# A change to a kernel

A Trainium2 kernel in Tile. Each change is traced through the code before it is run; then its result is given, and at the end why.

## The inputs

From the reference program:

~~~python
kernel_name = 'mk_xattn_seq_d2_seqx_r4_f3f353'
~~~

The reference program's inputs, by name, type and shape:

~~~text
x: float32 [8, 100, 512]
ctx_2048: float32 [8, 361, 512]
L0_xattn_w_q: float32 [512, 512]
L0_xattn_w_k: float32 [512, 512]
L0_xattn_w_v: float32 [512, 512]
L0_xattn_w_o: float32 [512, 512]
L0_xattn_alpha: float32 []
L1_xattn_ln1_scale: float32 [512]
L1_xattn_ln1_offset: float32 [512]
L1_xattn_wq1: float32 [512, 2048]
L1_xattn_bq1: float32 [2048]
L1_xattn_wk1: float32 [512, 2048]
L1_xattn_bk1: float32 [2048]
L1_xattn_wv1: float32 [512, 2048]
L1_xattn_bv1: float32 [2048]
L1_xattn_wo1: float32 [2048, 512]
L1_xattn_bo1: float32 [512]
L1_xattn_bias_k1: float32 [1, 1, 16, 128]
L1_xattn_bias_v1: float32 [1, 1, 16, 128]
L1_xattn_ln2_scale: float32 [512]
L1_xattn_ln2_offset: float32 [512]
L1_xattn_wq2: float32 [512, 2048]
L1_xattn_bq2: float32 [2048]
L1_xattn_wk2: float32 [512, 2048]
L1_xattn_bk2: float32 [2048]
L1_xattn_wv2: float32 [512, 2048]
L1_xattn_bv2: float32 [2048]
L1_xattn_wo2: float32 [2048, 512]
L1_xattn_bo2: float32 [512]
L1_xattn_bias_k2: float32 [1, 1, 16, 128]
L1_xattn_bias_v2: float32 [1, 1, 16, 128]
L1_xattn_ln_mlp_scale: float32 [512]
L1_xattn_ln_mlp_offset: float32 [512]
L1_xattn_w_fc1: float32 [512, 2048]
L1_xattn_b_fc1: float32 [2048]
L1_xattn_w_fc2: float32 [2048, 512]
L1_xattn_b_fc2: float32 [512]
~~~

## The kernel

This version passes the check below.

~~~python
import math
from contextlib import ExitStack
import concourse.bass as bass
import concourse.tile as tile
from concourse import mybir
from concourse.masks import make_identity
from concourse._compat import with_exitstack
F32 = mybir.dt.float32
AF = mybir.ActivationFunctionType
ALU = mybir.AluOpType
AX = mybir.AxisListType
PSUM = bass.MemoryType.PSUM
DRAM = bass.MemoryType.DRAM
B, L, S, D = 8, 100, 361, 512
H, K, F = 16, 128, 2048
P = 128
DT = D // P
S1 = S + 1
TS = S - 2 * P
QB = 2
NQ = QB * L
R = H * L
NG = 3
HEADS = ((0, 6), (6, 12), (12, 16))
ROWS = ((0, 576), (576, 1088), (1088, 1600))
PAIRS = ((64, 320), (576, 832), (1088, 1344))
WHOLE = ((0, 5), (5, 10), (10, 16))
LONE = 64
GWIDTH = 576
KH = 181
B11, B21, B22, T1, T2, T3, T4 = range(7)
LN_EPS = 1e-5
W_SLOTS, V_SLOTS, C_SLOTS, P_SLOTS = 6, 2, 3, 5
class Ring:
    def __init__(self, pool, shape, tag, slots, fill):
        self.pool, self.shape, self.tag, self.slots, self.fill = pool, shape, tag, slots, fill
        self.order, self.left, self.tiles, self.next = [], {}, {}, 0
    def plan(self, key):
        if key not in self.left:
            self.order.append(key)
            self.left[key] = 0
        self.left[key] += 1
    def issue(self):
        while self.next < len(self.order):
            if self.next >= self.slots and self.left[self.order[self.next - self.slots]]:
                return
            key = self.order[self.next]
            name = "_".join(map(str, key))
            self.tiles[key] = self.pool.tile(self.shape, F32, tag=self.tag, name=name)
            self.fill(key, self.tiles[key])
            self.next += 1
    def used(self, key):
        self.left[key] -= 1
        if not self.left[key]:
            del self.tiles[key]
@with_exitstack
def two_cross_attentions(ctx: ExitStack, tc: tile.TileContext, a: dict, out: bass.AP):
    nc = tc.nc
    const = ctx.enter_context(tc.tile_pool(name="const", bufs=1))
    wpool = ctx.enter_context(tc.tile_pool(name="w", bufs=W_SLOTS))
    vpool = ctx.enter_context(tc.tile_pool(name="v", bufs=V_SLOTS))
    cpool = ctx.enter_context(tc.tile_pool(name="c", bufs=C_SLOTS))
    opool = ctx.enter_context(tc.tile_pool(name="o", bufs=1))
    work = ctx.enter_context(tc.tile_pool(name="work", bufs=2))
    small = ctx.enter_context(tc.tile_pool(name="small", bufs=6))
    dram = ctx.enter_context(tc.tile_pool(name="scratch", bufs=1, space=DRAM))
    ps_s = ctx.enter_context(tc.tile_pool(name="ps_s", bufs=3, space=PSUM))
    ps_t = ctx.enter_context(tc.tile_pool(name="ps_t", bufs=2, space=PSUM))
    ps_mm = ctx.enter_context(tc.tile_pool(name="ps_mm", bufs=3, space=PSUM))
    def psum(pool, shape, name):
        return pool.tile(shape, F32, tag=pool.name, name=name)
    cTd = [dram.tile([P, 7 * 2 * KH], F32, tag=f"cTd{b}", name=f"cTd{b}") for b in range(B)]
    wkd = {}
    for l in range(2):
        for p in range(H // 2):
            wkd[l, p] = dram.tile([P, 2 * D], F32, tag=f"wkd{l}_{p}", name=f"wkd{l}_{p}")
    sbd, pbd = {}, {}
    for l in range(2):
        for b in range(B):
            sbd[l, b] = dram.tile([1, R], F32, tag=f"sbd{l}_{b}", name=f"sbd{l}_{b}")
            pbd[l, b] = dram.tile([1, R], F32, tag=f"pbd{l}_{b}", name=f"pbd{l}_{b}")
    def rows_of(ap):
        return ap.rearrange("(c p) n -> p c n", p=P)
    def fill_w(key, t):
        kind = key[0]
        if kind in ("wq", "wqe", "wkr", "wv"):
            l, p = key[1], key[-1]
            name = {"wq": "wq", "wqe": "wq", "wkr": "wk", "wv": "wv"}[kind]
            src = rows_of(a[f"L1_xattn_{name}{l + 1}"][:, p * 2 * K : (p + 1) * 2 * K])
        elif kind == "wkT":
            if key[2] == 0:
                return
            nc.sync.dma_start(out=t, in_=wkd[key[1], key[3]])
            return
        elif kind == "wo":
            l, _, c, half = key[1:]
            src = a[f"L1_xattn_wo{l + 1}"][half * 1024 : (half + 1) * 1024, c * P : (c + 1) * P]
            src = src.rearrange("(h p) n -> p h n", p=P)
        elif kind == "f1":
            src = rows_of(a["L1_xattn_w_fc1"][:, key[2] * 256 : (key[2] + 1) * 256])
        elif kind == "f2":
            c, half = key[2:]
            src = a["L1_xattn_w_fc2"][half * 1024 : (half + 1) * 1024, c * P : (c + 1) * P]
            src = src.rearrange("(h p) n -> p h n", p=P)
        else:
            return
        nc.sync.dma_start(out=t.rearrange("p (c n) -> p c n", c=src.shape[1]), in_=src)
    def fill_ctx(key, t):
        src = a["ctx_2048"][key[2]]
        nc.sync.dma_start(out=t[:, :2, :], in_=src[: 2 * P].rearrange("(c p) n -> p c n", p=P))
        nc.sync.dma_start(out=t[:TS, 2, :], in_=src[2 * P :])
    def fill_cT(key, t):
        if key[1] >= 0:
            nc.sync.dma_start(out=t.rearrange("p u c s -> p (u c s)"), in_=cTd[key[2]])
    rings = {
        "ctx": Ring(cpool, [P, 3, D], "ctx", C_SLOTS, fill_ctx),
        "cT": Ring(cpool, [P, 7, 2, KH], "cT", C_SLOTS, fill_cT),
        "w": Ring(wpool, [P, 1024], "w", W_SLOTS, fill_w),
        "v": Ring(vpool, [P, 1024], "v", V_SLOTS, fill_w),
    }
    def w4(key):
        return rings["w"].tiles[key].rearrange("p (c n) -> p c n", c=DT)
    def w8(key):
        return rings["w"].tiles[key].rearrange("p (h n) -> p h n", h=8)
    def w2(key):
        return rings["w"].tiles[key].rearrange("p (h n) -> p h n", h=2)
    units = []
    def unit(fn, *keys):
        return fn, keys
    def emit():
        for _, keys in units:
            for ring, key in keys:
                rings[ring].plan(key)
        for ring in rings.values():
            ring.issue()
        for fn, keys in units:
            fn()
            for ring, key in keys:
                rings[ring].used(key)
                rings[ring].issue()
    Z = const.tile([P, DT, QB, R], F32, tag="Z", name="Z")
    zf = Z.rearrange("p c b r -> p (c b r)")
    def carve(i):
        return zf[:, i * 2048 : (i + 1) * 2048].rearrange("p (c n) -> p c n", c=DT)
    wq0, wk0, wqk, wv0, wo0, woT = (carve(i) for i in range(6))
    qT0 = zf[:, :3200].rearrange("p (c n) -> p c n", c=DT)
    wvo = carve(2)
    q0s = zf[:, 8192 : 8192 + 1600].rearrange("p (c n) -> p c n", c=2)
    xs = [const.tile([L, D], F32, tag=f"x{b}", name=f"x{b}") for b in range(B)]
    for c in range(DT):
        rows = slice(c * P, (c + 1) * P)
        nc.sync.dma_start(out=wq0[:, c, :], in_=a["L0_xattn_w_q"][rows])
        nc.scalar.dma_start(out=wk0[:, c, :], in_=a["L0_xattn_w_k"][rows])
    for b in range(B):
        (nc.sync, nc.scalar)[b % 2].dma_start(out=xs[b], in_=a["x"][b])
    ident = const.tile([P, P], F32, tag="ident", name="ident")
    make_identity(nc, ident)
    alpha = const.tile([P, 1], F32, tag="alpha", name="alpha")
    nc.scalar.dma_start(out=alpha, in_=a["L0_xattn_alpha"].partition_broadcast(P))
    VA = ("bq1", "bk1", "bias_k1", "bv1", "bias_v1", "b_fc1")
    VC = ("bq2", "bk2", "bias_k2", "bv2", "bias_v2")
    VB = ("ln1_scale", "ln1_offset", "ln2_scale", "ln2_offset", "ln_mlp_scale", "ln_mlp_offset")
    VB += ("bo1", "bo2", "b_fc2")
    def rows_tile(names, n, i):
        t = zf[: len(names) * n, 12288 + i * P : 12288 + (i + 1) * P]
        for i, v in enumerate(names):
            v = a["L1_xattn_" + v]
            v = v.rearrange("o t h k -> (o t h) k") if len(v.shape) == 4 else v.rearrange("(h k) -> h k", k=P)
            nc.scalar.dma_start(out=t[i * n : (i + 1) * n, :], in_=v)
        return t
    rows_a = rows_tile(VA, H, 0)
    rows_c = rows_tile(VC, H, 1)
    rows_b = rows_tile(VB, DT, 2)
    vecs = const.tile([P, len(VA) + len(VC), H], F32, tag="vecs", name="vecs")
    vec_b = const.tile([P, len(VB), DT], F32, tag="vec_b", name="vec_b")
    vec = {v: vecs[:, i, :] for i, v in enumerate(VA + VC)}
    dv = const.tile([P, 2, H], F32, tag="dv", name="dv")
    dq = const.tile([P, 2, H], F32, tag="dq", name="dq")
    ones = const.tile([P, 1], F32, tag="ones", name="ones")
    nc.gpsimd.memset(ones, 1.0)
    E = const.tile([P, 2, DT, H], F32, tag="E", name="E")
    e0 = const.tile([H, 2], F32, tag="e0", name="e0")
    half = const.tile([L, 1], F32, tag="half", name="half")
    nc.gpsimd.memset(half, -0.5)
    mv = const.tile([L, B, 2], F32, tag="mv", name="mv")
    rstd = const.tile([L, B], F32, tag="rstd", name="rstd")
    ps_ = [const.tile([P, 3 * P], F32, tag=f"p{i}", name=f"p{i}") for i in range(P_SLOTS)]
    for t in ps_:
        nc.gpsimd.memset(t[:, S:], 0.0)
    def vectors():
        for names, t, n, dst in (
            (VA, rows_a, H, vecs[:, : len(VA), :]),
            (VC, rows_c, H, vecs[:, len(VA) :, :]),
            (VB, rows_b, DT, vec_b),
        ):
            m = len(names) * n
            pv = psum(ps_mm, [P, m], "pv")
            nc.tensor.transpose(pv, t, ident[:m, :m])
            nc.vector.tensor_copy(dst.rearrange("p n h -> p (n h)"), pv)
        for l in range(2):
            n = l + 1
            nc.vector.tensor_tensor(dv[:, l, :], vec[f"bias_v{n}"], vec[f"bv{n}"], ALU.subtract)
            nc.vector.tensor_tensor(dq[:, l, :], vec[f"bias_k{n}"], vec[f"bk{n}"], ALU.subtract)
            nc.vector.tensor_tensor(dq[:, l, :], dq[:, l, :], vec[f"bq{n}"], ALU.mult)
            pe = psum(ps_mm, [H, 1], f"pe{l}")
            nc.tensor.matmul(pe, dq[:, l, :], ones, start=True, stop=True)
            nc.vector.tensor_scalar(e0[:, l : l + 1], pe, 1.0 / math.sqrt(K), None, ALU.mult)
    count = [0]
    evacs = [0]
    def evacuate(dst, src):
        evacs[0] += 1
        if evacs[0] % 2:
            nc.vector.tensor_copy(dst, src)
        else:
            nc.scalar.copy(dst, src)
    def bias_score(i, rows, nsb):
        nc.gpsimd.tensor_copy(ps_[i % P_SLOTS][:rows, S:S1], nsb)
    def exps(i, sc, rows, n, nsb):
        p = ps_[i % P_SLOTS]
        nm = small.tile([P, 1], F32, tag="nm", name=f"nm_{i}")
        den = small.tile([P, 1], F32, tag="den", name=f"den_{i}")
        nc.vector.tensor_scalar(
            p[:rows, :S], sc[:rows, :S], -1.0, nsb, ALU.mult, ALU.min, accum_out=nm[:rows]
        )
        nc.scalar.activation(
            p[:rows, :n], p[:rows, :n], AF.Exp, bias=nm[:rows], scale=-1.0, accum_out=den[:rows]
        )
        return den
    def normalise(i, den, rows, n):
        p = ps_[i % P_SLOTS]
        rden = small.tile([P, 1], F32, tag="rden", name=f"rden_{i}")
        nc.vector.reciprocal(rden[:rows], den[:rows])
        nc.gpsimd.tensor_scalar(p[:rows, :n], p[:rows, :n], rden[:rows], 1.0, ALU.mult, ALU.mult)
    def transposed(i, rows, dst):
        p = ps_[i % P_SLOTS]
        pt = psum(ps_t, [P, 3, P], f"ppt_{i}")
        for k in range(3):
            nc.tensor.transpose(pt[:, k, :rows], p[:rows, k * P : (k + 1) * P], ident[:rows, :rows])
        evacuate(dst, pt[:, :, :rows])
    def ln_stats(b):
        st = small.tile([L, 6], F32, tag="stats", name=f"stats_{b}")
        nc.vector.bn_stats(st, xs[b])
        nc.vector.bn_aggr(mv[:, b, :], st)
        var = small.tile([L, 1], F32, tag="var", name=f"var_{b}")
        nc.vector.tensor_scalar(var, mv[:, b, 1:2], LN_EPS, None, ALU.add)
        nc.gpsimd.tensor_tensor(rstd[:, b : b + 1], var, half, ALU.pow)
    xT = opool.tile([P, DT, B * L], F32, tag="o", name="xT")
    def first():
        nc.scalar.dma_start(out=wv0, in_=rows_of(a["L0_xattn_w_v"]))
        nc.scalar.dma_start(out=wo0, in_=rows_of(a["L0_xattn_w_o"]))
        pqk = [psum(ps_mm if m < 3 else ps_s, [P, D], f"pqk_{m}") for m in range(DT)]
        for c in range(DT):
            for m in range(DT):
                nc.tensor.matmul(
                    pqk[m], wq0[:, c, m * P : (m + 1) * P], wk0[:, c, :], start=(c == 0), stop=(c == DT - 1)
                )
        for m in range(DT):
            nc.scalar.mul(wqk[:, m, :], pqk[m], 1.0 / math.sqrt(D))
        for c in range(DT):
            for hf in range(2):
                pt = psum(ps_t, [P, 4 * L], f"px_{c}_{hf}")
                for n in range(4):
                    nc.tensor.transpose(
                        pt[:, n * L : (n + 1) * L], xs[4 * hf + n][:, c * P : (c + 1) * P], ident[:L, :L]
                    )
                nc.vector.tensor_copy(xT[:, c, hf * 4 * L : (hf + 1) * 4 * L], pt)
        vectors()
        for m in range(DT):
            for hf in range(2):
                cols = slice(hf * 4 * L, (hf + 1) * 4 * L)
                ps = psum(ps_mm, [P, 4 * L], f"pq0_{m}_{hf}")
                for c in range(DT):
                    nc.tensor.matmul(
                        ps, wqk[:, c, m * P : (m + 1) * P], xT[:, c, cols], start=(c == 0), stop=(c == DT - 1)
                    )
                nc.vector.tensor_copy(qT0[:, m, cols], ps)
        for c in range(DT):
            ps = psum(ps_mm, [P, D], f"pwoT_{c}")
            for r in range(DT):
                nc.tensor.transpose(ps[:, r * P : (r + 1) * P], wo0[:, r, c * P : (c + 1) * P], ident)
            nc.scalar.copy(woT[:, c, :], ps)
        nc.gpsimd.tensor_tensor(q0s, qT0[:, :2, :], qT0[:, 2:, :], ALU.add)
        for m in range(DT):
            ps = psum(ps_mm, [P, D], f"pvo_{m}")
            for c in range(DT):
                nc.tensor.matmul(
                    ps, wv0[:, c, m * P : (m + 1) * P], woT[:, c, :], start=(c == 0), stop=(c == DT - 1)
                )
            nc.scalar.copy(wvo[:, m, :], ps)
    def ctx_transposed(b):
        ct, cx = rings["cT"].tiles["cT", -1, b], rings["ctx"].tiles["ctx", -1, b]
        nc.gpsimd.memset(ct[:, B22, :, KH - 1 :], 0.0)
        nc.gpsimd.memset(ct[:, T3, :, KH - 1 :], 0.0)
        for c in (2, 3, 0, 1):
            ps = psum(ps_mm, [P, S], f"pcT_{b}_{c}")
            for t in range(3):
                w = TS if t == 2 else P
                nc.tensor.transpose(ps[:, t * P : t * P + w], cx[:w, t, c * P : (c + 1) * P], ident[:w, :w])
            left, right, n = ps[:, :KH], ps[:, KH:], S - KH
            if c >= 2:
                nc.scalar.copy(ct[:, B21, c - 2, :], left)
                nc.scalar.copy(ct[:, B22, c - 2, :n], right)
            else:
                nc.scalar.copy(ct[:, B11, c, :], left)
                nc.vector.tensor_tensor(ct[:, T3, c, :n], right, ct[:, B22, c, :n], ALU.subtract)
        nc.vector.tensor_tensor(ct[:, T2], ct[:, B11], ct[:, T3], ALU.subtract)
        nc.vector.tensor_tensor(ct[:, T1], ct[:, B22], ct[:, T2], ALU.subtract)
        nc.vector.tensor_tensor(ct[:, T4], ct[:, B21], ct[:, T2], ALU.subtract)
        nc.sync.dma_start(out=cTd[b], in_=ct.rearrange("p u c s -> p (u c s)"))
    def plain_scores(sc, ct, q1, q2, q12):
        rows = q1.shape[2]
        for off, blocks in ((0, ((q1, B11), (q2, B21))), (KH, ((q1, T3), (q12, B22)))):
            n = 0
            for q, blk in blocks:
                for c in range(2):
                    nc.tensor.matmul(
                        sc[:rows, off : off + KH], q[:, c, :], ct[:, blk, c, :], start=(n == 0), stop=(n == 3)
                    )
                    n += 1
    den0 = {}
    def l0_scores(b):
        i = count[0]
        count[0] += 1
        ct = rings["cT"].tiles["cT", -1, b]
        sc = psum(ps_s, [P, 2 * KH], f"sc0_{b}")
        cols = slice(b * L, (b + 1) * L)
        plain_scores(sc, ct, qT0[:, :2, cols], qT0[:, 2:, cols], q0s[:, :, cols])
        den0[b] = i, exps(i, sc, L, S, None)
    def l0_out(b):
        i, den = den0.pop(b)
        normalise(i, den, L, S)
        cx = rings["ctx"].tiles["ctx", -1, b]
        pT = work.tile([P, 3, GWIDTH], F32, tag="pT", name=f"pT0_{b}")
        transposed(i, L, pT[:, :, :L])
        xc = work.tile([P, DT, L], F32, tag="h", name=f"xc_{b}")
        ps = psum(ps_mm, [P, DT, L], f"pxc_{b}")
        for c in range(DT):
            for t in range(3):
                w = TS if t == 2 else P
                nc.tensor.matmul(
                    ps[:, c, :], cx[:w, t, c * P : (c + 1) * P], pT[:w, t, :L], start=(t == 0), stop=(t == 2)
                )
        nc.scalar.copy(xc, ps)
        ps = psum(ps_mm, [L, D], f"pd0_{b}")
        for c in range(DT):
            nc.tensor.matmul(ps, xc[:, c, :], wvo[:, c, :], start=(c == 0), stop=(c == DT - 1))
        nc.vector.scalar_tensor_tensor(xs[b], ps, alpha[:L], xs[b], ALU.mult, ALU.add)
        ln_stats(b)
    def key0(kind, b):
        return kind, (kind, -1, b)
    def layer0_units(aside):
        res = [unit(first)]
        res.append(unit(lambda: ctx_transposed(0), key0("ctx", 0), key0("cT", 0)))
        for b in range(B):
            res.append(unit(lambda b=b: l0_scores(b), key0("cT", b)))
            if b + 1 < B:
                res.append(unit(lambda b=b: ctx_transposed(b + 1), key0("ctx", b + 1), key0("cT", b + 1)))
            res.append(unit(lambda b=b: l0_out(b), key0("ctx", b)))
            res += aside[2 * b : 2 * b + 2]
        return res
    hTs = {}
    def normed(n, q, c):
        if c == 0:
            if n < 2:
                hTs[n, q] = work.tile([P, DT, NQ], F32, tag="hT", name=f"hT_{n}_{q}", bufs=1)
            elif q % 2 == 0:
                t = cpool.tile([P, 7 * 2 * KH], F32, tag="cT", name=f"hT_{n}_{q}")
                t = t[:, : DT * 2 * NQ].rearrange("p (c n) -> p c n", c=DT)
                for i in range(2):
                    hTs[n, q + i] = t[:, :, i * NQ : (i + 1) * NQ]
                hTs["mlp", q // 2] = t
            for j in range(QB):
                b = q * QB + j
                h = work.tile([L, D], F32, tag="h", name=f"h_{n}_{b}")
                nc.vector.tensor_scalar(
                    h, xs[b], mv[:, b, 0:1], rstd[:, b : b + 1], ALU.subtract, ALU.mult
                )
                hTs["rows", j] = h
        pt = psum(ps_t, [P, NQ], f"ph_{n}_{q}_{c}")
        for j in range(QB):
            nc.tensor.transpose(
                pt[:, j * L : (j + 1) * L], hTs["rows", j][:, c * P : (c + 1) * P], ident[:L, :L]
            )
        nc.vector.tensor_scalar(
            hTs[n, q][:, c, :], pt, vec_b[:, 2 * n, c : c + 1], vec_b[:, 2 * n + 1, c : c + 1], ALU.mult, ALU.add
        )
    def bias_keys(l, p):
        w = w4(("wqe", l, p))
        tmp = w4(("tmp", l, p))
        n = l + 1
        cols = slice(p * 2 * K, (p + 1) * 2 * K)
        dk = work.tile([P, 2, 2 * K], F32, tag="h", name=f"dk_{l}_{p}")
        nc.sync.dma_start(
            out=dk[:, 0, :],
            in_=a[f"L1_xattn_bias_k{n}"].rearrange("o t h k -> (o t h k)")[cols].partition_broadcast(P),
        )
        nc.sync.dma_start(out=dk[:, 1, :], in_=a[f"L1_xattn_bk{n}"][cols].partition_broadcast(P))
        nc.gpsimd.tensor_tensor(dk[:, 0, :], dk[:, 0, :], dk[:, 1, :], ALU.subtract)
        for c in range(DT):
            nc.gpsimd.tensor_tensor(tmp[:, c, :], w[:, c, :], dk[:, 0, :], ALU.mult)
        e = small.tile([P, DT, 2], F32, tag="e", name=f"e_{l}_{p}", bufs=2)
        nc.vector.tensor_reduce(e, tmp.rearrange("p c (h k) -> p c h k", h=2), AX.X, ALU.add)
        nc.vector.tensor_scalar(E[:, l, :, 2 * p : 2 * p + 2], e, 1.0 / math.sqrt(K), None, ALU.mult)
    nsbs = {}
    def bias_scores(l, q):
        hT = hTs[l, q]
        ps = psum(ps_mm, [H, NQ], f"psb_{l}_{q}")
        for c in range(DT):
            nc.tensor.matmul(ps, E[:, l, c, :], hT[:, c, :], start=(c == 0), stop=(c == DT - 1))
        sT = work.tile([H, NQ], F32, tag="sT", name=f"sT_{l}_{q}", bufs=1)
        nc.vector.tensor_scalar(sT, ps, e0[:, l : l + 1], -1.0, ALU.add, ALU.mult)
        nsb = work.tile([P, QB, 13], F32, tag="nsb", name=f"nsb_{l}_{q}")
        for j in range(QB):
            d = sbd[l, q * QB + j]
            nc.sync.dma_start(
                out=d.rearrange("o (h t) -> (o h) t", h=H), in_=sT[:, j * L : (j + 1) * L]
            )
            d = d.rearrange("o r -> (o r)")
            with nc.allow_non_contiguous_dma(reason="one number per partition"):
                nc.sync.dma_start(out=nsb[:LONE, j, 0:1], in_=d[:LONE].rearrange("(t p) -> p t", p=LONE))
                nc.sync.dma_start(out=nsb[:, j, 1:], in_=d[LONE:].rearrange("(t p) -> p t", p=P))
        nsbs[l, q] = nsb
    def wk_transposed(l, p):
        raw, wkT = w4(("wkr", l, p)), w2(("wkT", l, 0, p))
        for j in range(2):
            pt = psum(ps_t, [P, D], f"pwk_{l}_{p}_{j}")
            for c in range(DT):
                nc.tensor.transpose(pt[:, c * P : (c + 1) * P], raw[:, c, j * K : (j + 1) * K], ident)
            evacuate(wkT[:, j, :], pt)
        nc.sync.dma_start(out=wkd[l, p], in_=rings["w"].tiles["wkT", l, 0, p])
    qs = {}
    def queries(l, q, h):
        w = w4(("wq", l, q, h // 2))
        ps = psum(ps_mm, [P, NQ], f"pq_{l}_{q}_{h}")
        for c in range(DT):
            nc.tensor.matmul(
                ps,
                w[:, c, (h % 2) * K : (h % 2 + 1) * K],
                hTs[l, q][:, c, :],
                start=(c == 0),
                stop=(c == DT - 1),
            )
        qs[h] = work.tile([P, NQ], F32, tag="q", name=f"q_{l}_{q}_{h}", bufs=3)
        nc.vector.tensor_scalar(
            qs[h], ps, vec[f"bq{l + 1}"][:, h : h + 1], 1.0 / math.sqrt(K), ALU.add, ALU.mult
        )
    def wide_queries(l, q, h):
        w = w2(("wkT", l, q, h // 2))
        for c2 in range(2):
            ps = psum(ps_mm, [P, 2, NQ], f"pqw_{l}_{q}_{h}_{c2}")
            for c in range(2):
                cc = 2 * c2 + c
                nc.tensor.matmul(
                    ps[:, c, :], w[:, h % 2, cc * P : (cc + 1) * P], qs[h], start=True, stop=True
                )
            evacuate(
                Z[:, 2 * c2 : 2 * c2 + 2, :, h * L : (h + 1) * L],
                ps.rearrange("p c (b t) -> p c b t", b=QB),
            )
    pTs, dens, sums = {}, {}, {}
    def lone_tile(l, q, j):
        i = count[0]
        count[0] += 1
        nsb = nsbs[l, q][:LONE, j, 0:1]
        bias_score(i, LONE, nsb)
        both = work.tile([P, 2, LONE], F32, tag="sums", name=f"both_{l}_{q}_{j}")
        nc.gpsimd.tensor_tensor(both, Z[:, :2, j, :LONE], Z[:, 2:, j, :LONE], ALU.add)
        sc = psum(ps_s, [P, 2 * KH], f"sc_{l}_{q}_{j}")
        plain_scores(sc, rings["cT"].tiles["cT", l, q * QB + j], Z[:, :2, j, :LONE], Z[:, 2:, j, :LONE], both)
        dens[l, q, j, 0] = i, exps(i, sc, LONE, S1, nsb), LONE
    def pair_sums(l, q, j, r):
        a1, a2 = Z[:, :, j, r : r + P], Z[:, :, j, r + P : r + 2 * P]
        t = work.tile([P, 3, 2, P], F32, tag="sums", name=f"sums_{l}_{q}_{j}_{r}")
        nc.gpsimd.tensor_tensor(t[:, 0], a2[:, :2, :], a2[:, 2:, :], ALU.add)
        nc.gpsimd.tensor_tensor(t[:, 1], t[:, 0], a1[:, :2, :], ALU.subtract)
        nc.gpsimd.tensor_tensor(t[:, 2], a1[:, 2:, :], t[:, 1], ALU.subtract)
        nc.gpsimd.tensor_tensor(a2[:, :2, :], a2[:, :2, :], a1[:, :2, :], ALU.subtract)
        sums[l, q, j, r] = {
            "A11": a1[:, :2, :], "A12": a1[:, 2:, :], "A22": a2[:, 2:, :],
            "S1": t[:, 0], "S2": t[:, 1], "S3": a2[:, :2, :], "S4": t[:, 2],
        }
    state = {}
    def product(ps, a, blk, first):
        st = state["now"]
        for c in range(2):
            nc.tensor.matmul(
                ps[:, :KH],
                st["a"][a][:, c, :],
                st["ct"][:, blk, c, :],
                start=(first and c == 0),
                stop=(c == 1),
                skip_group_check=not first,
            )
    def pair_part(l, q, j, r, part):
        key = l, q, j, r
        if part == 0:
            st = {"a": sums.pop(key), "ct": rings["cT"].tiles["cT", l, q * QB + j]}
            state[key] = st
            k = (r - LONE) // P + 1
            st["nsb"] = [nsbs[l, q][:, j, k + n : k + n + 1] for n in range(2)]
            st["i"] = [count[0], count[0] + 1]
            count[0] += 2
            st["p"] = [ps_[i % P_SLOTS] for i in st["i"]]
        st = state["now"] = state[key]
        p, n = st["p"], S - KH
        if part == 0:
            st["x"] = psum(ps_s, [P, KH], f"sx_{l}_{q}_{j}_{r}")
            product(st["x"], "A11", B11, True)
            nc.scalar.copy(p[0][:, :KH], st["x"])
            st["z"] = psum(ps_s, [P, KH], f"sz_{l}_{q}_{j}_{r}")
            product(st["z"], "S1", T1, True)
            nc.scalar.copy(p[1][:, KH:S], st["z"][:, :n])
        elif part == 1:
            product(st["x"], "S2", T2, False)
            nc.scalar.copy(p[0][:, KH:S], st["x"][:, :n])
            product(st["z"], "S4", B22, False)
            for m in range(2):
                nc.gpsimd.tensor_scalar(p[m][:, S:S1], st["nsb"][m], -1.0, 1.0, ALU.mult, ALU.mult)
            nc.vector.tensor_tensor(p[0][:, KH:S], st["z"][:, :n], p[0][:, KH:S], ALU.add)
        elif part == 2:
            product(st["x"], "S3", T3, False)
            y = psum(ps_s, [P, KH], f"sy_{l}_{q}_{j}_{r}")
            product(y, "A12", B21, True)
            nc.vector.tensor_tensor(p[1][:, KH:S], st["x"][:, :n], p[1][:, KH:S], ALU.add)
            nc.vector.tensor_tensor(p[0][:, :KH], y, p[0][:, :KH], ALU.add)
            pair_exps(key, 0)
        else:
            product(st["x"], "A22", T4, False)
            nc.scalar.copy(p[1][:, :KH], st["x"])
            pair_exps(key, 1)
    def pair_exps(key, m):
        l, q, j, r = key
        st = state[key]
        p, i = st["p"][m], st["i"][m]
        nm = small.tile([P, 1], F32, tag="nm", name=f"nm_{i}")
        den = small.tile([P, 1], F32, tag="den", name=f"den_{i}")
        nc.vector.tensor_reduce(nm, p[:, :S1], AX.X, ALU.max, negate=True)
        nc.scalar.activation(p[:, :S1], p[:, :S1], AF.Exp, bias=nm, accum_out=den)
        dens[l, q, j, r + m * P] = i, den, P
    def row_tile_normed(l, q, j, r):
        i, den, rows = dens[l, q, j, r]
        normalise(i, den, rows, S1)
    def row_tile_transposed(l, q, g, j, r):
        i, _, rows = dens.pop((l, q, j, r))
        r0, r1 = ROWS[g]
        if r == r0:
            pTs[l, q, g, j] = work.tile([P, 3, GWIDTH], F32, tag="pT", name=f"pT_{l}_{q}_{g}_{j}")
        transposed(i, rows, pTs[l, q, g, j][:, :, r - r0 : r - r0 + rows])
        if r + rows == r1:
            b = q * QB + j
            nc.sync.dma_start(out=pbd[l, b][:, r0:r1], in_=pTs[l, q, g, j][TS : TS + 1, 2, : r1 - r0])
    def mixed(l, q, g, j, c, r0, r1):
        cx = rings["ctx"].tiles["ctx", l, q * QB + j]
        ps = psum(ps_mm, [P, r1 - r0], f"pc_{l}_{q}_{g}_{j}_{c}_{r0}")
        pT = pTs[l, q, g, j][:, :, r0 - ROWS[g][0] : r1 - ROWS[g][0]]
        for k in range(3):
            w = TS if k == 2 else P
            nc.tensor.matmul(ps, cx[:w, k, c * P : (c + 1) * P], pT[:w, k, :], start=(k == 0), stop=(k == 2))
        evacuate(Z[:, c, j, r0:r1], ps)
    oTs, pbs = {}, {}
    def bias_probs(l, q, g):
        h0, h1 = WHOLE[g]
        t = work.tile([P, QB, 600], F32, tag="pb", name=f"pb_{l}_{q}_{g}", bufs=1)
        for j in range(QB):
            src = pbd[l, q * QB + j].rearrange("o r -> (o r)")[h0 * L : h1 * L]
            nc.sync.dma_start(out=t[:, j, : (h1 - h0) * L], in_=src.partition_broadcast(P))
        pbs[l, q] = t, h0
    def head_out(l, q, h):
        if (l, q) not in oTs:
            oTs[l, q] = opool.tile([P, H, NQ], F32, tag="o", name=f"oT_{l}_{q}")
        w = rings["v"].tiles["wv", l, q, h // 2].rearrange("p (c n) -> p c n", c=DT)
        t, h0 = pbs[l, q]
        add = t[:, :, (h - h0) * L : (h - h0 + 1) * L]
        nc.gpsimd.tensor_scalar(add, add, dv[:, l, h : h + 1], 1.0, ALU.mult, ALU.mult)
        ps = psum(ps_mm, [P, NQ], f"po_{l}_{q}_{h}")
        for c in range(DT):
            nc.tensor.matmul(
                ps,
                w[:, c, (h % 2) * K : (h % 2 + 1) * K],
                Z[:, c, :, h * L : (h + 1) * L],
                start=(c == 0),
                stop=(c == DT - 1),
            )
        nc.vector.scalar_tensor_tensor(
            oTs[l, q][:, h, :].rearrange("p (b t) -> p b t", b=QB),
            ps.rearrange("p (b t) -> p b t", b=QB),
            vec[f"bv{l + 1}"][:, h : h + 1],
            add,
            ALU.add,
            ALU.add,
        )
    ys = {}
    def attn_out(l, q, c):
        if c == 0:
            ys[l, q] = work.tile([P, DT, NQ], F32, tag="y", name=f"y_{l}_{q}", bufs=1)
        ps = psum(ps_mm, [P, NQ], f"pwo_{l}_{q}_{c}")
        for h in range(H):
            w = w8(("wo", l, q, c, h // 8))
            nc.tensor.matmul(ps, w[:, h % 8, :], oTs[l, q][:, h, :], start=(h == 0), stop=(h == H - 1))
        nc.scalar.activation(ys[l, q][:, c, :], ps, AF.Identity, bias=vec_b[:, 6 + l, c : c + 1])
    def back(y, off, b, then):
        ps = psum(ps_t, [L, D], f"pb_{b}")
        for c in range(DT):
            nc.tensor.transpose(ps[:, c * P : (c + 1) * P], y[:, c, off : off + L], ident)
        nc.vector.tensor_tensor(xs[b], ps, xs[b], ALU.add)
        then(b)
    gs = {}
    def hidden(hf, f):
        if f % 8 == 0:
            if f == 0:
                t = opool.tile([P, 8, 2 * NQ], F32, tag="o", name=f"g_{hf}_{f}")
            else:
                t = zf[:, (2 + hf) * 3200 : (3 + hf) * 3200].rearrange("p (f t) -> p f t", f=8)
            gs[hf, f // 8] = t
        w = w4(("f1", hf, f // 2))
        ps = psum(ps_mm, [P, 2 * NQ], f"pg_{hf}_{f}")
        for c in range(DT):
            nc.tensor.matmul(
                ps, w[:, c, (f % 2) * P : (f % 2 + 1) * P], hTs["mlp", hf][:, c, :], start=(c == 0), stop=(c == DT - 1)
            )
        nc.scalar.activation(gs[hf, f // 8][:, f % 8, :], ps, AF.Gelu, bias=vec["b_fc1"][:, f : f + 1])
    def mlp_out(hf, c):
        if c == 0:
            n = DT * 2 * NQ
            ys["mlp", hf] = zf[:, hf * n : (hf + 1) * n].rearrange("p (c t) -> p c t", c=DT)
        ps = psum(ps_mm, [P, 2 * NQ], f"pf_{hf}_{c}")
        for f in range(16):
            w = w8(("f2", hf, c, f // 8))
            nc.tensor.matmul(ps, w[:, f % 8, :], gs[hf, f // 8][:, f % 8, :], start=(f == 0), stop=(f == 15))
        nc.scalar.activation(ys["mlp", hf][:, c, :], ps, AF.Identity, bias=vec_b[:, 8, c : c + 1])
    def store(b):
        nc.sync.dma_start(out=out[b], in_=xs[b])
    W = "w"
    steps = [(l, q, g) for l in range(2) for q in range(B // QB) for g in range(NG)]
    def e_units(l):
        return [
            unit(lambda p=p: bias_keys(l, p), (W, ("wqe", l, p)), (W, ("tmp", l, p))) for p in range(H // 2)
        ]
    def project_units(n):
        l, q, g = steps[n]
        res = []
        if g == 0:
            res += [unit(lambda c=c: normed(l, q, c)) for c in range(DT)]
            res.append(unit(lambda: bias_scores(l, q)))
        later = None
        h0, h1 = HEADS[g]
        ready = next(h for h in range(H) if (h + 1) * L >= PAIRS[g][0] + 2 * P)
        for h in range(h0, h1):
            if q == 0 and (h % 2 == 0 or h == h0):
                key = "wkT", l, 0, h // 2
                if h % 2 == 0:
                    res.append(unit(lambda p=h // 2: wk_transposed(l, p), (W, ("wkr", l, h // 2)), (W, key)))
            res.append(unit(lambda h=h: queries(l, q, h), (W, ("wq", l, q, h // 2))))
            if later:
                res += later
            later = [unit(lambda h=h: wide_queries(l, q, h), (W, ("wkT", l, q, h // 2)))]
            if h == ready:
                later.append(unit(lambda: pair_sums(l, q, 0, PAIRS[g][0])))
        return res + later
    def mix_units(n, j):
        l, q, g = steps[n]
        r0, r1 = ROWS[g]
        parts = [(r0, r1)] if r1 - r0 <= 512 else [(r0, (r0 + r1) // 2), ((r0 + r1) // 2, r1)]
        return [
            unit(lambda c=c, r0=r0, r1=r1: mixed(l, q, g, j, c, r0, r1), ("ctx", ("ctx", l, q * QB + j)))
            for c in range(DT)
            for r0, r1 in parts
        ]
    def out_units(n):
        l, q, g = steps[n]
        return [unit(lambda h=h: head_out(l, q, h), ("v", ("wv", l, q, h // 2))) for h in range(*WHOLE[g])]
    def close_units(l, q):
        res = [
            unit(lambda c=c: attn_out(l, q, c), (W, ("wo", l, q, c, 0)), (W, ("wo", l, q, c, 1)))
            for c in range(DT)
        ]
        res += [unit(lambda j=j: back(ys[l, q], j * L, q * QB + j, ln_stats)) for j in range(QB)]
        return res
    def mlp_units(hf):
        norm = [unit(lambda q=q, c=c: normed(2, q, c)) for q in (2 * hf, 2 * hf + 1) for c in range(DT)]
        hid = [unit(lambda f=f: hidden(hf, f), (W, ("f1", hf, f // 2))) for f in range(F // P)]
        mlp = [
            unit(lambda c=c: mlp_out(hf, c), (W, ("f2", hf, c, 0)), (W, ("f2", hf, c, 1))) for c in range(DT)
        ]
        end = [unit(lambda j=j: back(ys["mlp", hf], j * L, hf * 4 + j, store)) for j in range(4)]
        return norm, hid, mlp, end
    def woven(x, y):
        res, k = [], 0
        for n, u in enumerate(x):
            res.append(u)
            upto = (n + 1) * len(y) // len(x)
            res += y[k:upto]
            k = upto
        return res
    def score_units(n, j):
        l, q, g = steps[n]
        key = "cT", ("cT", l, q * QB + j)
        pairs = [PAIRS[g][0], PAIRS[g][0] + 2 * P]
        res = []
        def end(r):
            return [
                unit(lambda: row_tile_normed(l, q, j, r)),
                unit(lambda: row_tile_transposed(l, q, g, j, r)),
            ]
        late = []
        if g == 0:
            res.append([unit(lambda: lone_tile(l, q, j), key)])
            late = end(0)
        for m, r in enumerate(pairs):
            after = [r + 2 * P] if m == 0 else [pairs[0]] if j == 0 else []
            for part in range(4):
                u = [unit(lambda r=r, part=part: pair_part(l, q, j, r, part), key)]
                if part == 0:
                    u = late[:1] + u
                if part == 1:
                    u += late[1:]
                    jj = j if m == 0 else j + 1
                    u += [unit(lambda x=x, jj=jj: pair_sums(l, q, jj, x)) for x in after]
                res.append(u)
            e0, e1 = end(r), end(r + P)
            res[-1] = e0[:1] + res[-1]
            res.append(e0[1:] + e1[:1])
            late = [unit(lambda: None)] + e1[1:]
        res.append(late[1:])
        return res
    units += layer0_units(e_units(0))
    units += project_units(0)
    for n, (l, q, g) in enumerate(steps):
        ahead = project_units(n + 1) if n + 1 < len(steps) else []
        half_ahead = (len(ahead) + 1) // 2
        for j in range(QB):
            fill = []
            if j == 0 and n and g == 1 and (l, q) != (0, 0):
                pl, pq, _ = steps[n - 2]
                fill += close_units(pl, pq)
            mix = mix_units(n, 0) if j else mix_units(n - 1, 1) if n else []
            part = ahead[:half_ahead] if j == 0 else ahead[half_ahead:]
            fill += woven(part, mix) if len(part) > len(mix) else woven(mix, part) if mix else part
            if j == 0 and n:
                fill.append(unit(lambda n=n: bias_probs(*steps[n - 1])))
                fill += out_units(n - 1)
            if l == 0 and q == 1:
                k = 2 * g + j
                fill += e_units(1)[4 * k // 3 : 4 * (k + 1) // 3]
            groups = score_units(n, j)
            k = 0
            for i, us in enumerate(groups):
                units += us
                upto = (i + 1) * len(fill) // len(groups)
                units += fill[k:upto]
                k = upto
    n = len(steps) - 1
    drain = mix_units(n, 1) + [unit(lambda: bias_probs(*steps[n]))] + out_units(n)
    drain += close_units(1, B // QB - 1)
    norm, hid, mlp, end = mlp_units(0)
    norm1, hid1, mlp1, end1 = mlp_units(1)
    units += woven(drain, norm)
    units += hid + woven(mlp, norm1) + woven(hid1, end) + mlp1 + end1
    emit()
_OUT = ((B, L, D), "float32")
def kernel(**inputs):
    import numpy as _np
    import concourse.bacc as _bacc
    from concourse.bass_utils import run_bass_kernel_spmd as _run
    nc = _bacc.Bacc("TRN2", target_bir_lowering=False, num_devices=1)
    arrays, args = {}, {}
    for name, value in inputs.items():
        v = _np.ascontiguousarray(value)
        arrays[f"in_{name}_dram"] = v
        args[name] = nc.dram_tensor(
            f"in_{name}_dram", v.shape, mybir.dt.from_np(v.dtype), kind="ExternalInput"
        ).ap()
    shape, dtype = _OUT
    out = nc.dram_tensor("out_0_dram", shape, mybir.dt.from_np(_np.dtype(dtype)), kind="ExternalOutput").ap()
    with tile.TileContext(nc) as tc:
        two_cross_attentions(tc, args, out)
    r = _run(nc, [arrays], core_ids=[0])
    return r.results[0]["out_0_dram"]
~~~

## The check

Each version is built for the chip and then run in the instruction-level simulator with its race detector on. The run must end, and the outputs must be finite and agree with the reference within bounds. A version can fail by a data race, a semaphore race, a deadlock, NaN or inf, wrong values, a read of memory that it has not written, or a refusal by the build. The simulator fills memory that was never written with NaN and refuses most reads of bytes that still belong to an earlier tile. Tile gives a tile its slot at its first write; tiles of one tag take their slots in the order in which the code first writes them, while other ready work may be reordered; a deadlock over slots is found when the kernel is built.

## Change 1, to the kernel above

~~~diff
--- before.py
+++ after.py
@@ -29,8 +29,9 @@
 GWIDTH = 576
 KH = 181
 B11, B21, B22, T1, T2, T3, T4 = range(7)
+A11, A12, A22, A13, A23, A33, M1, M2, M3, M4 = range(10)
 LN_EPS = 1e-5
-W_SLOTS, V_SLOTS, C_SLOTS, P_SLOTS = 6, 2, 3, 5
+W_SLOTS, V_SLOTS, C_SLOTS, P_SLOTS = 6, 2, 2, 5
 class Ring:
     def __init__(self, pool, shape, tag, slots, fill):
         self.pool, self.shape, self.tag, self.slots, self.fill = pool, shape, tag, slots, fill
@@ -64,12 +65,11 @@
     work = ctx.enter_context(tc.tile_pool(name="work", bufs=2))
     small = ctx.enter_context(tc.tile_pool(name="small", bufs=6))
     dram = ctx.enter_context(tc.tile_pool(name="scratch", bufs=1, space=DRAM))
-    ps_s = ctx.enter_context(tc.tile_pool(name="ps_s", bufs=3, space=PSUM))
-    ps_t = ctx.enter_context(tc.tile_pool(name="ps_t", bufs=2, space=PSUM))
-    ps_mm = ctx.enter_context(tc.tile_pool(name="ps_mm", bufs=3, space=PSUM))
+    ps_s = ps_t = ps_mm = ctx.enter_context(tc.tile_pool(name="ps", bufs=8, space=PSUM))
     def psum(pool, shape, name):
         return pool.tile(shape, F32, tag=pool.name, name=name)
     cTd = [dram.tile([P, 7 * 2 * KH], F32, tag=f"cTd{b}", name=f"cTd{b}") for b in range(B)]
+    cxd = [dram.tile([P, 10 * P], F32, tag=f"cxd{b}", name=f"cxd{b}") for b in range(B)]
     wkd = {}
     for l in range(2):
         for p in range(H // 2):
@@ -105,15 +105,30 @@
         else:
             return
         nc.sync.dma_start(out=t.rearrange("p (c n) -> p c n", c=src.shape[1]), in_=src)
-    def fill_ctx(key, t):
+    def fill_ctx0(key, t):
         src = a["ctx_2048"][key[2]]
+        t = t[:, : 3 * D].rearrange("p (k n) -> p k n", k=3)
         nc.sync.dma_start(out=t[:, :2, :], in_=src[: 2 * P].rearrange("(c p) n -> p c n", p=P))
         nc.sync.dma_start(out=t[:TS, 2, :], in_=src[2 * P :])
+    def fill_ctx(key, t):
+        if key[1] < 0:
+            return fill_ctx0(key, t)
+        src = a["ctx_2048"][key[2]]
+        t = t.rearrange("p (m u n) -> p m u n", m=2, n=P)
+        nc.sync.dma_start(out=t[:, :, A11, :], in_=src[:P].rearrange("p (m n) -> p m n", m=2)[:, :, :P])
+        nc.sync.dma_start(
+            out=t[:, :, A12:A13, :], in_=src[P : 2 * P].rearrange("p (m u n) -> p m u n", m=2, n=P)
+        )
+        nc.sync.dma_start(
+            out=t[:TS, :, A13:A33, :], in_=src[2 * P :].rearrange("p (m u n) -> p m u n", m=2, n=P)
+        )
+        nc.sync.dma_start(out=t[:, :, A33:, :], in_=cxd[key[2]].rearrange("p (m u n) -> p m u n", m=2, n=P))
     def fill_cT(key, t):
         if key[1] >= 0:
             nc.sync.dma_start(out=t.rearrange("p u c s -> p (u c s)"), in_=cTd[key[2]])
     rings = {
-        "ctx": Ring(cpool, [P, 3, D], "ctx", C_SLOTS, fill_ctx),
+        "ctx": Ring(cpool, [P, 20 * P], "ctx", C_SLOTS, fill_ctx),
+        "ctx0": Ring(work, [P, 9 * GWIDTH // 2], "pT", 2, fill_ctx0),
         "cT": Ring(cpool, [P, 7, 2, KH], "cT", C_SLOTS, fill_cT),
         "w": Ring(wpool, [P, 1024], "w", W_SLOTS, fill_w),
         "v": Ring(vpool, [P, 1024], "v", V_SLOTS, fill_w),
@@ -287,8 +302,22 @@
                     ps, wv0[:, c, m * P : (m + 1) * P], woT[:, c, :], start=(c == 0), stop=(c == DT - 1)
                 )
             nc.scalar.copy(wvo[:, m, :], ps)
+    def ctx0(b):
+        t = rings["ctx0" if b % 2 else "ctx"].tiles["ctx", -1, b]
+        return t[:, : 3 * D].rearrange("p (k n) -> p k n", k=3)
+    def ctx_sums(b):
+        cx = ctx0(b).rearrange("p k (m u n) -> p k m u n", m=2, n=P)
+        t = work.tile([P, 2, 5, P], F32, tag="pb", name=f"msum_{b}", bufs=1)
+        nc.gpsimd.tensor_tensor(t[:, :, 1], cx[:, 0, :, 1], cx[:, 1, :, 1], ALU.add)
+        nc.gpsimd.tensor_tensor(t[:, :, 2], t[:, :, 1], cx[:, 0, :, 0], ALU.subtract)
+        nc.gpsimd.tensor_tensor(t[:, :, 3], cx[:, 0, :, 1], cx[:, 0, :, 0], ALU.subtract)
+        nc.gpsimd.tensor_tensor(t[:, :, 4], cx[:, 1, :, 0], t[:, :, 2], ALU.subtract)
+        nc.gpsimd.tensor_tensor(t[:TS, :, 0], cx[:TS, 2, :, 0], cx[:TS, 2, :, 1], ALU.subtract)
+        out = cxd[b].rearrange("p (m u n) -> p m u n", m=2, n=P)
+        nc.sync.dma_start(out=out[:, :, 1:, :], in_=t[:, :, 1:, :])
+        nc.sync.dma_start(out=out[:TS, :, 0, :], in_=t[:TS, :, 0, :])
     def ctx_transposed(b):
-        ct, cx = rings["cT"].tiles["cT", -1, b], rings["ctx"].tiles["ctx", -1, b]
+        ct, cx = rings["cT"].tiles["cT", -1, b], ctx0(b)
         nc.gpsimd.memset(ct[:, B22, :, KH - 1 :], 0.0)
         nc.gpsimd.memset(ct[:, T3, :, KH - 1 :], 0.0)
         for c in (2, 3, 0, 1):
@@ -328,9 +357,12 @@
         den0[b] = i, exps(i, sc, L, S, None)
     def l0_out(b):
         i, den = den0.pop(b)
-        normalise(i, den, L, S)
-        cx = rings["ctx"].tiles["ctx", -1, b]
-        pT = work.tile([P, 3, GWIDTH], F32, tag="pT", name=f"pT0_{b}")
+        rden = small.tile([P, 1], F32, tag="rden", name=f"rden_{i}")
+        nc.vector.reciprocal(rden[:L], den[:L])
+        p = ps_[i % P_SLOTS]
+        nc.vector.tensor_scalar(p[:L, :S], p[:L, :S], rden[:L], None, ALU.mult)
+        cx = ctx0(b)
+        pT = work.tile([P, 3, P], F32, tag="sums", name=f"pT0_{b}")
         transposed(i, L, pT[:, :, :L])
         xc = work.tile([P, DT, L], F32, tag="h", name=f"xc_{b}")
         ps = psum(ps_mm, [P, DT, L], f"pxc_{b}")
@@ -347,7 +379,7 @@
         nc.vector.scalar_tensor_tensor(xs[b], ps, alpha[:L], xs[b], ALU.mult, ALU.add)
         ln_stats(b)
     def key0(kind, b):
-        return kind, (kind, -1, b)
+        return "ctx0" if kind == "ctx" and b % 2 else kind, (kind, -1, b)
     def layer0_units(aside):
         res = [unit(first)]
         res.append(unit(lambda: ctx_transposed(0), key0("ctx", 0), key0("cT", 0)))
@@ -356,6 +388,7 @@
             if b + 1 < B:
                 res.append(unit(lambda b=b: ctx_transposed(b + 1), key0("ctx", b + 1), key0("cT", b + 1)))
             res.append(unit(lambda b=b: l0_out(b), key0("ctx", b)))
+            res.append(unit(lambda b=b: ctx_sums(b), key0("ctx", b)))
             res += aside[2 * b : 2 * b + 2]
         return res
     hTs = {}
@@ -544,19 +577,58 @@
         i, _, rows = dens.pop((l, q, j, r))
         r0, r1 = ROWS[g]
         if r == r0:
-            pTs[l, q, g, j] = work.tile([P, 3, GWIDTH], F32, tag="pT", name=f"pT_{l}_{q}_{g}_{j}")
-        transposed(i, rows, pTs[l, q, g, j][:, :, r - r0 : r - r0 + rows])
+            t = work.tile([P, 9 * GWIDTH // 2], F32, tag="pT", name=f"pT_{l}_{q}_{g}_{j}")
+            pTs[l, q, g, j] = t[:, : 9 * (r1 - r0) // 2].rearrange("p (u n) -> p u n", u=9)
+        t = pTs[l, q, g, j]
+        t3 = t[:, :6, :].rearrange("p (k h) n -> p k (h n)", k=3)
+        transposed(i, rows, t3[:, :, r - r0 : r - r0 + rows])
         if r + rows == r1:
             b = q * QB + j
-            nc.sync.dma_start(out=pbd[l, b][:, r0:r1], in_=pTs[l, q, g, j][TS : TS + 1, 2, : r1 - r0])
-    def mixed(l, q, g, j, c, r0, r1):
-        cx = rings["ctx"].tiles["ctx", l, q * QB + j]
-        ps = psum(ps_mm, [P, r1 - r0], f"pc_{l}_{q}_{g}_{j}_{c}_{r0}")
-        pT = pTs[l, q, g, j][:, :, r0 - ROWS[g][0] : r1 - ROWS[g][0]]
-        for k in range(3):
-            w = TS if k == 2 else P
-            nc.tensor.matmul(ps, cx[:w, k, c * P : (c + 1) * P], pT[:w, k, :], start=(k == 0), stop=(k == 2))
-        evacuate(Z[:, c, j, r0:r1], ps)
+            nc.sync.dma_start(out=pbd[l, b][:, r0:r1], in_=t3[TS : TS + 1, 2, :])
+            nc.gpsimd.tensor_tensor(t[:, 6], t[:, 1], t[:, 0], ALU.subtract)
+            nc.gpsimd.tensor_tensor(t[:, 1], t[:, 1], t[:, 3], ALU.subtract)
+            nc.gpsimd.tensor_tensor(t[:, 7], t[:, 3], t[:, 6], ALU.subtract)
+            nc.gpsimd.tensor_tensor(t[:, 8], t[:, 2], t[:, 7], ALU.subtract)
+    mixes = {}
+    def mixed(l, q, g, j, m, part):
+        cx = rings["ctx"].tiles["ctx", l, q * QB + j].rearrange("p (m u n) -> p m u n", m=2, n=P)[:, m]
+        pT = pTs[l, q, g, j]
+        r0, r1 = ROWS[g]
+        h = (r1 - r0) // 2
+        c11, c12 = Z[:, 2 * m, j, r0 : r0 + h], Z[:, 2 * m, j, r0 + h : r1]
+        c21, c22 = Z[:, 2 * m + 1, j, r0 : r0 + h], Z[:, 2 * m + 1, j, r0 + h : r1]
+        def add(ps, blk, u, first=False, last=True, w=P):
+            nc.tensor.matmul(
+                ps, cx[:w, blk, :], pT[:w, u, :], start=first, stop=last, skip_group_check=not first
+            )
+        name = f"{l}_{q}_{g}_{j}_{m}"
+        if part == 0:
+            x, z = psum(ps_mm, [P, h], f"mx_{name}"), psum(ps_mm, [P, h], f"mz_{name}")
+            mixes[m] = x, z
+            add(x, A11, 0, True)
+            nc.scalar.copy(c11, x)
+            add(z, M1, 6, True, False)
+            add(z, A23, 5, w=TS)
+            nc.scalar.copy(c22, z)
+            return
+        x, z = mixes[m]
+        if part == 1:
+            add(x, M2, 7)
+            nc.scalar.copy(c12, x)
+            add(z, M4, 3, False, False)
+            add(z, A33, 5, w=TS)
+            nc.vector.tensor_tensor(c12, z, c12, ALU.add)
+        elif part == 2:
+            add(x, M3, 1)
+            y = psum(ps_mm, [P, h], f"my_{name}")
+            add(y, A12, 2, True, False)
+            add(y, A13, 4, w=TS)
+            nc.vector.tensor_tensor(c22, x, c22, ALU.add)
+            nc.vector.tensor_tensor(c11, y, c11, ALU.add)
+        else:
+            add(x, A22, 8, False, False)
+            add(x, A23, 4, w=TS)
+            nc.scalar.copy(c21, x)
     oTs, pbs = {}, {}
     def bias_probs(l, q, g):
         h0, h1 = WHOLE[g]
@@ -659,12 +731,10 @@
         return res + later
     def mix_units(n, j):
         l, q, g = steps[n]
-        r0, r1 = ROWS[g]
-        parts = [(r0, r1)] if r1 - r0 <= 512 else [(r0, (r0 + r1) // 2), ((r0 + r1) // 2, r1)]
         return [
-            unit(lambda c=c, r0=r0, r1=r1: mixed(l, q, g, j, c, r0, r1), ("ctx", ("ctx", l, q * QB + j)))
-            for c in range(DT)
-            for r0, r1 in parts
+            unit(lambda m=m, part=part: mixed(l, q, g, j, m, part), ("ctx", ("ctx", l, q * QB + j)))
+            for m in range(2)
+            for part in range(4)
         ]
     def out_units(n):
         l, q, g = steps[n]
~~~

### Trace

1. The hunks in order.
 - Names A11..M4 = 0..9 are added, and `C_SLOTS` goes 3 to 2.
 - Three PSUM pools become one, `bufs=8`, tag "ps".
 - New DRAM tiles `cxd[b]` are [128, 1280].
 - `fill_ctx0` and `fill_ctx` fill a [128, 2560] tile. A ring "ctx0" sits in `work`, tag "pT", with 2 slots.
 - `ctx_sums` is new and writes to tag "pb".
 - `l0_out` normalises on VectorE and puts pT0 in tag "sums".
 - `key0` routes odd b to "ctx0".
 - pT becomes nine blocks, with four GpSimd differences.
 - `mixed` becomes four parts per m, and `mix_units` gives 8 units.

2. Space, in bytes per partition. ctx goes from 3·6144 = 18432 to 2·10240 = 20480. cT goes from 3·10136 = 30408 to 2·10136 = 20272. pT goes from 2·6912 to 2·10368, which is +6912. pb goes from 4800 to 5120, which is +320. The net is 2048 − 10136 + 6912 + 320 = −856, so SBUF shrinks. PSUM is 8 slots of one bank, as 3+2+3 was. The widest tile is still 512 fp32.

3. Do the products give the right block result? Per m, output row block i is c = 2m+i, and column half h of block k is t[2k+h].
 - `ctx_sums` gives M1 = A21+A22, M2 = M1−A11, M3 = A21−A11, M4 = A12−M2, and slot A33 = A13−A23.
 - pT gives t6 = B12−B11, t1 = B12−B22, t7 = B22−t6, t8 = B21−t7. t6 is taken before t1 is overwritten, and t7 uses t3, which is untouched.
 - Part 0: x = A11·B11, c11 = x; z = M1·t6 + A23·B32, c22 = z.
 - Part 1: x += M2·t7, c12 = x; z += M4·B22 + (A13−A23)·B32, and c12 = z + c12. That is Winograd's C12, with the tail A13·B32 after the A23 terms cancel.
 - Part 2: x += M3·t1, where both signs are flipped, so the product is the usual one. c22 = x + c22, with tail A23·B32. y = A12·B21 + A13·B31, added to c11.
 - Part 3: x += A22·t8 + A23·B31, giving c21.
 All four agree with the direct sum.

4. Indices. For g=0, r1−r0 = 576, so the tile holds 9·288 = 2592 = `9 * GWIDTH // 2` columns. For g=1,2 it uses 2304 columns with n=256. `t3` merges (h n), which are contiguous, and each transposed slice lands at r−r0 in [k, 2n]. The bias row `t3[TS : TS + 1, 2, :]` is t[4:6], which the differences never write. Matmuls on the third block stop at w=105, so the bias row stays out. The rows of g=0, namely 64+4·128 = 576, are all written before the GpSimd operations.

5. Who writes each block of the ctx tile? A11 comes from `src[:P]`, A12/A22 from `t[:, :, A12:A13, :]` (slots 1,2), and A13/A23 from rows :105 (slots 3,4). Slots 5..9 come from `cxd`, whose five blocks are in the same order as `msum`. Shapes are [128,2,128], [128,2,2,128], [105,2,2,128] and [128,2,5,128]. All match.

6. Is all of `cxd` written? `out[:TS, :, 0, :]` writes only 105 rows of block 0, while the fill `in_=cxd[key[2]]...` reads 128. Rows 105..127 of block 0 are never written and would be NaN. They land in slot A33 rows 105..127. The matmul on A33 passes `w=TS`, so no arithmetic reads them. The DRAM tile has its own tag, and no earlier tile's bytes are there. What remains is a plain copy of unwritten DRAM. Whether the check objects to the copy itself cannot be settled from the printed lines. This stays open as the main risk.

7. PSUM accumulation over reads. x is started once, read by ScalarE, then added to with start=False. The Trainium skill's page on PSUM says bits stay set until the next `first_mm` on that bank, that engine reads do not change them, and that a synchronised read of a partial sum is allowed. Each tile owns its bank. z begins with `add(z, M1, 6, True, False)`, checked and left open, and is closed by a call with `skip_group_check=True`. In the passing `product`, the first group closes with a checked call, so this combination is new. Whether the checker sees an open group at the copy is not shown, which is a second, smaller doubt. The bits themselves come out right, since the start covers all 128 partitions and h columns.

8. Can the shared PSUM tag deadlock? Long-lived tiles are score x, z with y in part 2, and mix x, z with y: at most six. Slots come from a free pool, so two stay for the short tiles. `first` holds four pqk tiles, and its transposes follow their evacuation. No cycle is formed.

9. Ring cT with 2 slots. Index 8, ("cT",0,0), is issued when l0_scores(6) ends, so its DMA is written before `ctx_transposed(7)` first writes (-1,7). By then (-1,5) and (-1,6) have had all their uses, so both slots can free. Index 9 needs l0_scores(7) done. In the middle, cT(l,2q+2) is issued after step g=2, j=0, and its first use is in the next step. The MLP tiles "hT" for q=0 and q=2 take the two slots after the last scores.

10. Ring ctx. Its order is (-1,0),(-1,2),(-1,4),(-1,6),(0,0)... Key (-1,4) is issued after `ctx_sums(0)` and first used after l0_scores(3). Key (0,0) is issued after `ctx_sums(4)`, and its fill reads cxd[0], stored long before. Key (0,2) comes when mix(2,0) ends in step 2, j=1, and is used in step 3, j=1. Every `tiles[...]` lookup finds its key. Ring ctx0 holds b=1,3, then 5, then 7, and ends with `ctx_sums(7)`. The first pT of step 0 comes later, so the tag does not cycle.

11. Later pT tiles: pT(n,0) is released by mix(n,0) in step n, j=1, before pT(n+1,0) is first written. `mixes[m]` is rewritten only after part 3 of the earlier use. Z halves are written after the scores of that j and g, and before `out_units(n-1)`, whose units follow the whole weave.

12. Operand legality. All new GpSimd operations are in SBUF. Each VectorE add takes one PSUM input. GpSimd reads rows that semaphores cover. `ctx_sums` has a local `out` and leaves the outer one alone. `tensor_scalar(..., rden[:L], None, ALU.mult)` is a form used elsewhere, in layer 0 and `e0`. The "sums" tile of 1536 bytes fits its 3072-byte slot.

13. Weighing. Algebra, ring order, space and PSUM slots hold. The riskiest access is the fill's read of cxd block 0, rows 105..127; for values it is closed by `add(z, A33, 5, w=TS)`. If the check objects to the copy, that would be the first failure, as a read of unwritten memory. The forecast is a pass with that reservation.

Verdict before the run: it passes the check (chance of passing: 66 in 100).

### Result

The version produced NaN or inf.

~~~text
NonfiniteError: cxd0_89 has 5888 nan elements, 3.5937499999999996%
~~~

## Trying a fix

Step 6 found it: block 0 of `cxd[b]` is stored for 105 rows only. The message's 5888 NaN elements in `cxd0` are the missing 23 rows × 2 × 128, out of 128 × 1280. Step 13 closed it by the later `w=TS` for values only and left the copy itself open.

~~~diff
--- before.py
+++ after.py
@@ -309,4 +309,5 @@
         cx = ctx0(b).rearrange("p k (m u n) -> p k m u n", m=2, n=P)
         t = work.tile([P, 2, 5, P], F32, tag="pb", name=f"msum_{b}", bufs=1)
+        nc.gpsimd.memset(t[:, :, 0], 0.0)
         nc.gpsimd.tensor_tensor(t[:, :, 1], cx[:, 0, :, 1], cx[:, 1, :, 1], ALU.add)
         nc.gpsimd.tensor_tensor(t[:, :, 2], t[:, :, 1], cx[:, 0, :, 0], ALU.subtract)
@@ -314,7 +315,5 @@
         nc.gpsimd.tensor_tensor(t[:, :, 4], cx[:, 1, :, 0], t[:, :, 2], ALU.subtract)
         nc.gpsimd.tensor_tensor(t[:TS, :, 0], cx[:TS, 2, :, 0], cx[:TS, 2, :, 1], ALU.subtract)
-        out = cxd[b].rearrange("p (m u n) -> p m u n", m=2, n=P)
-        nc.sync.dma_start(out=out[:, :, 1:, :], in_=t[:, :, 1:, :])
-        nc.sync.dma_start(out=out[:TS, :, 0, :], in_=t[:TS, :, 0, :])
+        nc.sync.dma_start(out=cxd[b], in_=t.rearrange("p m u n -> p (m u n)"))
     def ctx_transposed(b):
         ct, cx = rings["cT"].tiles["cT", -1, b], ctx0(b)
~~~

The memset gives block 0 a zero on all 128 rows, the subtraction then overwrites the first 105, and one store writes all 1280 columns of `cxd[b]`. No space is added, and the order in tag "pb" stays. The main remaining risk is a second fault hidden behind the first: the groups of `z` and `y` that open with the group check and close with `skip_group_check=True`. That makes a pass likely, not certain. Chance of passing: 75 in 100.

The patched version stopped with an error in the simulator.

~~~text
RuntimeError: Attempt to read from psum tensor mz_0_0_0_0_0_1698 but that data is in the middle of an accumulation group. 
~~~

### A second try, on top of the first

The first fault is gone: no NaN is reported, and a fault that it hid now shows. The message names `mz_0_0_0_0_0`, the `z` of step 0 (l, q, g, j, m all 0). In part 0, `add(z, M1, 6, True, False)` opens its group with the check on and no stop. The closing `add(z, A23, 5, w=TS)` carries the stop but has `skip_group_check=True`, because `add` derives it from `not first`. The stop is thus likely not counted, and `nc.scalar.copy(c22, z)` finds the group open. Step 7 named this doubt. `product` uses checked calls for its whole first group. The repair here closes a checked group with a checked call; `y` in part 2 has the same slip. Later additions skip the check throughout, as `product` does.

~~~diff
--- before.py
+++ after.py
@@ -597,7 +597,12 @@
         c11, c12 = Z[:, 2 * m, j, r0 : r0 + h], Z[:, 2 * m, j, r0 + h : r1]
         c21, c22 = Z[:, 2 * m + 1, j, r0 : r0 + h], Z[:, 2 * m + 1, j, r0 + h : r1]
-        def add(ps, blk, u, first=False, last=True, w=P):
+        def add(ps, blk, u, first=False, last=True, w=P, opened=False):
             nc.tensor.matmul(
-                ps, cx[:w, blk, :], pT[:w, u, :], start=first, stop=last, skip_group_check=not first
+                ps,
+                cx[:w, blk, :],
+                pT[:w, u, :],
+                start=first,
+                stop=last,
+                skip_group_check=not (first or opened),
             )
         name = f"{l}_{q}_{g}_{j}_{m}"
@@ -608,5 +613,5 @@
             nc.scalar.copy(c11, x)
             add(z, M1, 6, True, False)
-            add(z, A23, 5, w=TS)
+            add(z, A23, 5, w=TS, opened=True)
             nc.scalar.copy(c22, z)
             return
@@ -622,5 +627,5 @@
             y = psum(ps_mm, [P, h], f"my_{name}")
             add(y, A12, 2, True, False)
-            add(y, A13, 4, w=TS)
+            add(y, A13, 4, w=TS, opened=True)
             nc.vector.tensor_tensor(c22, x, c22, ALU.add)
             nc.vector.tensor_tensor(c11, y, c11, ALU.add)
~~~

The first groups of `z` and `y` now open and close with checked calls, as `product` does, so both should be closed when read. The later pairs on `z` and `x` skip the check from first to last, a form the passing kernel already reads after. No operand, flag or space changes. What remains is a fault further on, such as a slot or value error in the later steps, so a pass is likely. Chance of passing: 85 in 100.

The patched version passed the check.

The run confirms both repairs together; the patched version was not run on a chip. The first writes all of `cxd[b]`. The second closes the checked groups of `z` and `y` with checked calls; the matmuls compute as before, so it only quiets the simulator's group check. No run tested the `y` hunk alone. "The stop is thus likely not counted" infers checker code not shown; the pass agrees. "No operand, flag or space changes" is wrong: `skip_group_check` changes on two calls, `start` and `stop` on none.

## Why change 1 failed

The rule of the first fault stands in the check: unwritten memory holds NaN, and a read of it can fail, a DMA's included, whether or not arithmetic uses the value later. Before the change no partial block passed through DRAM: the third context chunk came from the input as `t[:TS, 2, :]`. On a chip the copy would bring stale bytes into rows 105 to 127 of slot A33, whose users read rows 0 to 104 only.

The second rule comes from the simulator: PSUM data may not be read inside an open accumulation group. The runs bear out that a group opened with the check on needs its stop on a checked call. The old `mixed` ran each group from start to stop without `skip_group_check`.

The trace in hindsight. Step 6 found the bytes and said they "would be NaN", then held that "Whether the check objects to the copy itself cannot be settled from the printed lines". The stated check settles it: a DMA reads its source. Step 13 fell back on `w=TS`, which shows only that a chip's result is unharmed. It also named the failure as an unwritten read, whereas the run reports NaN. The size was computable beforehand.

Step 7's "second, smaller doubt" was a real second fault, which the NaN hid until the first try removed it. Step 7 had seen that the combination was new beside the passing `product`, and the forecast should have weighed it as a likely failure. By the Trainium skill's page on PSUM, the written-bits follow the start flags, so the sums on a chip are not in question. Step 12's precedent does not match: before the change, every printed `tensor_scalar` call with `None` takes a number as its first scalar, not a [P, 1] operand such as `rden[:L]`. The passing run accepts the call.

To carry over. When a change spills a tile to DRAM scratch and reloads it, compare the rows and columns stored with those loaded, block by block. Rows that the later matmuls skip still count as read by the DMA under this check. When an accumulation group opens with the group check on, see that the call with its stop has the check on too.
